# A change to a kernel

A Trainium2 kernel in raw Bass for eight cores. Each change is traced through the code before it is run; then its result is given, and at the end why.

## The inputs

From the reference program:

~~~python
kernel_name = 'mk_prb_d1_jaxref_1024_a08d0b'
def setup_inputs(seed: int = 0):
    np.random.seed(seed)
    _w = jnp.asarray
    def _L0_attn_setup():
        import jax, jax.numpy as jnp
        import numpy as np
        NUM_HEADS = 16
        PAD_ID = 0.0
        key = jax.random.key(seed)
        ks = jax.random.split(key, 9)
        B, T, C = (2, 2048, 1024)
        x = jax.random.normal(ks[0], (B, T, C), dtype=jnp.float32)
        lim = (6.0 / (C + C)) ** 0.5
        def w(k):
            return jax.random.uniform(k, (C, C), dtype=jnp.float32, minval=-lim, maxval=lim)
        def b(k):
            return jax.random.uniform(k, (C,), dtype=jnp.float32)
        return {'x': x, 'wq_w': w(ks[1]), 'wq_b': b(ks[2]), 'wk_w': w(ks[3]), 'wk_b': b(ks[4]), 'wv_w': w(ks[5]), 'wv_b': b(ks[6]), 'wo_w': w(ks[7]), 'wo_b': b(ks[8])}
    _L0_attn_in = _L0_attn_setup()
    def _L0_ffn_setup():
        import jax, jax.numpy as jnp
        import numpy as np
        B, S, D_MODEL, D_HIDDEN = (4, 2048, 1024, 4096)
        def act_quant(x):
            scale = 127.0 / jnp.clip(jnp.max(jnp.abs(x), axis=-1, keepdims=True), 1e-05)
            return jnp.clip(jnp.round(x * scale), -128, 127) / scale
        def weight_quant(w):
            scale = 1.0 / jnp.clip(jnp.mean(jnp.abs(w)), 1e-05)
            return jnp.clip(jnp.round(w * scale), -1, 1) / scale
        def bit_linear(x, w):
            xq = x + jax.lax.stop_gradient(act_quant(x) - x)
            wq = w + jax.lax.stop_gradient(weight_quant(w) - w)
            return jnp.einsum('bsd,hd->bsh', xq, wq)
        def depthwise_conv1d(x_bcl, w, b):
            y = jax.lax.conv_general_dilated(x_bcl, w, window_strides=(1,), padding=[(1, 1)], dimension_numbers=('NCH', 'OIH', 'NCH'), feature_group_count=x_bcl.shape[1])
            return y + b[None, :, None]
        key = jax.random.key(seed)
        ks = jax.random.split(key, 5)
        lim1 = 1.0 / np.sqrt(D_MODEL)
        lim2 = 1.0 / np.sqrt(D_HIDDEN)
        limc = 1.0 / np.sqrt(3.0)
        return {'x': jax.random.normal(ks[0], (B, S, D_MODEL), dtype=jnp.float32), 'w1': jax.random.uniform(ks[1], (D_HIDDEN, D_MODEL), jnp.float32, -lim1, lim1), 'conv_w': jax.random.uniform(ks[2], (D_HIDDEN, 1, 3), jnp.float32, -limc, limc), 'conv_b': jax.random.uniform(ks[3], (D_HIDDEN,), jnp.float32, -limc, limc), 'w2': jax.random.uniform(ks[4], (D_MODEL, D_HIDDEN), jnp.float32, -lim2, lim2)}
    _L0_ffn_in = _L0_ffn_setup()
    _d = {
        "L0_attn_x": _L0_attn_in["x"],
        "L0_attn_wq_w": _L0_attn_in["wq_w"],
        "L0_attn_wq_b": _L0_attn_in["wq_b"],
        "L0_attn_wk_w": _L0_attn_in["wk_w"],
        "L0_attn_wk_b": _L0_attn_in["wk_b"],
        "L0_attn_wv_w": _L0_attn_in["wv_w"],
        "L0_attn_wv_b": _L0_attn_in["wv_b"],
        "L0_attn_wo_w": _L0_attn_in["wo_w"],
        "L0_attn_wo_b": _L0_attn_in["wo_b"],
        "L0_ffn_w1": _L0_ffn_in["w1"],
        "L0_ffn_conv_w": _L0_ffn_in["conv_w"],
        "L0_ffn_conv_b": _L0_ffn_in["conv_b"],
        "L0_ffn_w2": _L0_ffn_in["w2"],
    }
    _x0 = _d["L0_attn_x"]
    _d["L0_attn_x"] = jax.random.normal(jax.random.fold_in(jax.random.key(seed), 1), (8, 2048, 1024), dtype=_x0.dtype)
    del _x0
    return _d
~~~

## The kernel

This version passes the check below. Parts that the changes do not touch are left out, as marked.

~~~python
import numpy as np
import ml_dtypes
from contextlib import ExitStack
import concourse.bass as bass
import concourse.mybir as mybir
from concourse.bass_utils import run_bass_kernel_spmd
from concourse.alu_op_type import AluOpType as OP
F32 = mybir.dt.float32
BF16 = mybir.dt.bfloat16
FP8 = mybir.dt.float8e4
AF = mybir.ActivationFunctionType
AX = mybir.AxisListType.X
T, C, H, DH, DF = 2048, 1024, 16, 64, 4096
NT = T // 128
NCH = C // 128
NJC = DF // 128
NHP = H // 2
QB = 512
NQB = T // QB
TBS = 512
NTB = T // TBS
M32 = 12582912.0
M64 = 6755399441055744.0
EPS = 1e-5
B0 = 20.0
W1CH = 32
W2CH = 32
NP = 5
NB1 = 4
def _build():
    nc = bass.Bass("TRN2", target_bir_lowering=False)
    def din(name, shape, dt=F32):
        return nc.dram_tensor(name, list(shape), dt, kind="ExternalInput").ap()
    x_d = din("x", (T, C))
    wq_d = din("wq_t", (8, 128, 1024)); wk_d = din("wk_t", (8, 128, 1024))
    wv_d = din("wv_t", (4, 128, 2048)); wo_d = din("wo_t", (C, C))
    w1_d = din("w1_t", (C, DF)); w2_d = din("w2_t", (DF, C))
    cw_d = din("cw", (128, 96)); cb_d = din("cb", (128, 32))
# ... lines 39 to 43 left out
    out_d = nc.dram_tensor("out", [T, C], F32, kind="ExternalOutput").ap()
    w1q_d = nc.dram_tensor("w1q_stage", [NJC // 2, 128, 2048], FP8, kind="Internal").ap()
    w2q_d = nc.dram_tensor("w2q_stage", [NJC // 2, 128, 2048], FP8, kind="Internal").ap()
    res_d = nc.dram_tensor("res_stage", [T, C], F32, kind="Internal").ap()
    st = ExitStack()
    E = st.enter_context
    semn, cnt = {}, {}
    def sem(name):
        if name not in semn:
            semn[name] = E(nc.semaphore(name))
            cnt[name] = 0
        return semn[name]
    def inc(name, by=1):
        sem(name); cnt[name] += by
        return cnt[name]
    def val(name):
        sem(name); return cnt[name]
    identf = E(nc.sbuf_tensor("identf_s", [128, 128], F32))
    identb = E(nc.sbuf_tensor("identb_s", [128, 128], BF16))
    ones128 = E(nc.sbuf_tensor("ones128_s", [128, 128], F32))
    bqc = E(nc.sbuf_tensor("bqc", [128, 8], F32))
    bkc = E(nc.sbuf_tensor("bkc", [128, 8], F32))
    bvc = E(nc.sbuf_tensor("bvc", [128, 8], F32))
    cws = E(nc.sbuf_tensor("cws", [128, 96], F32))
    cwe = E(nc.sbuf_tensor("cwe_s", [128, 192], F32))
    cbc = E(nc.sbuf_tensor("cbc", [128, 32], F32))
    meff = E(nc.sbuf_tensor("meff", [128, 1], F32))
    meffneg = E(nc.sbuf_tensor("meffneg", [128, 1], F32))
    keep = E(nc.sbuf_tensor("keep", [128, 16], F32))
    negm = E(nc.sbuf_tensor("negm", [128, 16], F32))
    rstd = E(nc.sbuf_tensor("rstd", [128, 16], F32))
    mvar = E(nc.sbuf_tensor("mvar", [128, 2 * 16], F32))
    mvv = mvar.ap().rearrange("p (t k) -> p t k", k=2)
    vpe = E(nc.sbuf_tensor("vpe", [128, 16], F32))
    mhalf = E(nc.sbuf_tensor("mhalf", [128, 1], F32))
    shc = E(nc.sbuf_tensor("shc", [128, 16], F32))
    bst = E(nc.sbuf_tensor("bst", [128, 2 * 12], F32))
    wsum = E(nc.sbuf_tensor("wsum", [128, 2 * 32], F32))
    sw = E(nc.sbuf_tensor("sw", [128, 2], F32))
    mw = E(nc.sbuf_tensor("mw", [128, 2], F32))
    tiny = E(nc.sbuf_tensor("tiny", [128, 16], F32))
    mx4 = E(nc.sbuf_tensor("mx4", [128, 4], F32))
    rc4 = E(nc.sbuf_tensor("rc4", [128, 4], F32))
    rden = E(nc.sbuf_tensor("rden", [128, 8], F32))
    xqT = E(nc.sbuf_tensor("xqT", [128, NCH * 2048], BF16))
    xqTv = xqT.ap().rearrange("p (c t) -> p c t", c=NCH)
    att = ExitStack()
    A = att.enter_context
    xnT = A(nc.sbuf_tensor("xnT", [128, NCH * 2048], BF16))
    xnTv = xnT.ap().rearrange("p (c t) -> p c t", c=NCH)
    wv_sb = A(nc.sbuf_tensor("wv_sb", [128, 2 * 4096], BF16))
    wqk = A(nc.sbuf_tensor("wqk", [128, 4 * 1024], BF16))
    g_xh = nc.sbuf_tensor("xhead", [128, 8 * 1024], F32); xh = g_xh.__enter__()
    g_xh.__exit__(None, None, None)
    ctx = A(nc.sbuf_tensor("ctx", [128, NCH * 2048], BF16))
    ctxv = ctx.ap().rearrange("p (c t) -> p c t", c=NCH)
    strm = A(nc.sbuf_tensor("strm", [128, 4 * 1024], F32))
    g_z8 = nc.sbuf_tensor("z8", [128, 4 * 1024], FP8); z8 = g_z8.__enter__()
    g_z8.__exit__(None, None, None)
    qbuf = A(nc.sbuf_tensor("qbuf", [128, 2 * 1024], BF16))
    kT = A(nc.sbuf_tensor("kroll", [128, 2 * 2048], BF16))
    kTv = kT.ap().rearrange("p (s t) -> p s t", s=2)
    qT = A(nc.sbuf_tensor("qT", [128, 4 * 512], BF16))
    v_sb = A(nc.sbuf_tensor("v_sb", [128, NT * H * 65], BF16))
    v_v = v_sb.ap().rearrange("p (t h d) -> p t h d", t=NT, h=H)
    probs = A(nc.sbuf_tensor("probs", [128, NP * 1024], BF16))
    cn = A(nc.sbuf_tensor("cn", [128, 2 * 512], BF16))
    cnv = cn.ap().rearrange("p (s q d) -> p s q d", s=2, q=4)
    psV = A(nc.psum_tensor("psV", [128, 1024], F32))
    psQ = A(nc.psum_tensor("psQ", [128, 1024], F32))
    psS = A(nc.psum_tensor("psS", [128, 2048], F32))
    blk = E(nc.Block())
    def on(engname, fn):
        getattr(blk, engname)(fn)
    def w_src(ch):
        if ch < W1CH:
            r, h = ch // 4, ch % 4
            return w1_d[r * 128:(r + 1) * 128, h * 1024:(h + 1) * 1024]
        return w2_d[(ch - W1CH) * 128:(ch - W1CH + 1) * 128, :]
    NW = W1CH + W2CH
    NIT = NHP * NQB
    NSTEP = NIT * NT
    HS = NT - 6
# ... lines 127 to 129 left out
    V_AT = (5, 6, 6, 7, 7, 8, 9, 9, 10, 10, 11, 12, 13, 14, 15, 16)
    for ti in range(NT):
        head_after.setdefault(V_AT[ti], []).append(("v", ti, 0))
    head_after = {i: head_after.get(i, []) for i in range(NT + 1)}
    for i in range(1, NT + 1):
        jobs += head_after[i]
    strm_items = []
    for n in range(NT):
        strm_items += [("w", ch) for ch in range(4 * n, 4 * n + 4)] + [("x", n)]
    strm_items.insert(strm_items.index(("x", NT - 1)), ("m", 0))
    strm_items += [("gap", 0)] + [("z", ch) for ch in range(NW)]
    part_us = {"w": [1.2], "x": [0.9, 1.2, 0.5, 1.8], "m": [0.3], "gap": [14.0],
               "z": [0.8, 0.8, 0.9]}
    evac_us = {"k": 0.75, "q": 0.75, "v": 0.5, "t": 0.75, "x": 0.65, "m": 1.0}
    norm_us = 1.3
    n_pieces = {"k": 8, "q": 8, "v": 8, "t": 1, "x": 1, "m": 1}
    last_piece = {k: n - 1 for k, n in n_pieces.items()}
    piece_cost = {"k": 1.0, "q": 1.0, "v": 0.55, "t": 0.3, "x": 0.3, "m": 0.5}
    evac_steps = {"k": 2, "q": 2, "v": 2, "t": 2, "x": 2, "m": 2}
    cap_full = [1.2, 2.4, 2.4, 0.6, 0.6] + [1.8] * 11
    cap_less = [1.0, 2.0, 2.0, 0.4, 0.4] + [1.2] * 11
    due = {}
    for it in range(NIT):
        hp, s0 = it // NQB, it * NT
        big = [("v", (2 * it + m) % NT, 1 + (2 * it + m) // NT) for m in range(2)
               if 2 * it + m < 3 * NT]
        if hp < NHP - 1:
            big.insert(0, ("k", hp + 1, it % NQB))
        if it < NIT - 2:
            big.insert(1 if it >= 4 else 0, ("q", it + 2, 0))
        for m, job in enumerate(big):
            due[job] = max(HS + 1, s0 + (0, 4, 8, 10)[m])
        if it >= 1:
            due[("t", it - 1, 0)] = s0 + 5
    def place_jobs():
        pieces = {i: [] for i in range(NSTEP)}
        wait_list = sorted(due, key=lambda jb: due[jb])
        free_at, last = [HS + 2, HS + 2], 1
        cur, nxt, credit = None, 0, 0
        for step in range(HS, NSTEP):
            cap = cap_full if step < 25 * NT else cap_less
            credit = min(credit + cap[step % NT], 2.3)
            while credit > 0.3:
                ready = [jb for jb in wait_list if due[jb] <= step]
                small = [jb for jb in ready if jb[0] in "txm"]
                big = [jb for jb in ready if jb[0] in "kqv"]
                free = [b for b in (1 - last, last) if free_at[b] <= step]
                if cur is not None and small and n_pieces[cur[0]] - nxt >= 3 and (
                        free_at[1 - bank[cur]] <= step):
                    job, p, b = small[0], 0, 1 - bank[cur]
                elif cur is not None:
                    job, p, b = cur, nxt, bank[cur]
                elif free and ready:
                    job, p, b = (big or small)[0], 0, free[0]
                else:
# ... lines 185 to 190 left out
                if p == n_pieces[job[0]] - 1:
                    free_at[b] = step + evac_steps[job[0]]
                    cur = None if job == cur else cur
                else:
                    cur, nxt = job, p + 1
        assert cur is None and not wait_list, (cur, wait_list)
        return pieces
    bank = {j: n % 2 for n, j in enumerate(jobs)}
    step_pieces = place_jobs()
    room = []
    for i in range(NSTEP):
        used = sum(evac_us[j[0]] for j, p in step_pieces[i] if p == last_piece[j[0]])
        used += norm_us if i % NT == 1 and i >= NT else 0
        room.append(1.1 - used)
    room_at, acc = [], 0.0
    for i in range(NSTEP):
        acc = max(0.0, acc + room[i]) if HS + 2 <= i < NSTEP - 40 else acc
        room_at.append(max(acc, room_at[-1] if i else 0.0))
    total_us = sum(sum(part_us[k]) for k, _ in strm_items)
    step_strm = {i: [] for i in range(NSTEP)}
    ready_x, ready_m = {}, 0
    acc = 0.0
    for kind, n in strm_items:
        for part, us in enumerate(part_us[kind]):
            pos = acc / total_us * room_at[-1]
            i = next(i for i in range(NSTEP) if room_at[i] > pos)
            if kind != "gap":
                step_strm[i].append((kind, n, part))
            if kind == "x" and part == 3:
                ready_x[n] = i
            if kind == "m":
# ... lines 222 to 226 left out
    step_pieces = place_jobs()
    first_z = min(i for i in range(NSTEP) for e in step_strm[i] if e[0] == "z")
    done_at = {jb: step for step in range(NSTEP) for jb, p in step_pieces[step]}
    assert done_at[("m", 0, 0)] < first_z and done_at[("x", NT - 1, 1)] < first_z
    assert all(done_at[("q", it, 0)] < it * NT - 2 for it in range(2, NIT))
    assert all(done_at[("k", hp, b)] < hp * 64 + 4 * b - 2 for hp in range(1, NHP) for b in range(4))
    assert all(done_at[("v", ti, q)] < q * 128 + ti - 1 for q in range(1, 4) for ti in range(NT))
    step_jobs = {i: [j for j, p in step_pieces[i] if p == last_piece[j[0]]] for i in range(NSTEP)}
    for i in range(NSTEP):
        jobs += step_jobs[i]
    bank[("t", NIT - 1, 0)] = 1 - bank[jobs[-1]]
    jobs.append(("t", NIT - 1, 0))
    jidx = {j: n for n, j in enumerate(jobs)}
    prev_in_bank = {j: max((n for n, e in enumerate(jobs[:jidx[j]]) if bank[e] == bank[j]),
                           default=None) for j in jobs}
    NJOB = len(jobs)
    J_QKV = max(n for n, j in enumerate(jobs) if j[0] in "kqv") + 1
    J_X = max(n for n, j in enumerate(jobs) if j[0] == "x") + 1
    pv_at = {i: [] for i in range(HS, NSTEP + 1)}
    for g in range(HS - 1, NSTEP):
        late = {0: 2, 1: 1, 2: 1}.get(g % NT, 0)
        pv_at[g + 1 + late].append(g)
    def slot(j):
        n = bank[j]
        return psQ[:, n * 512:(n + 1) * 512]
    loads = [e for e in strm_items if e[0] in "wxz"]
    lidx = {e: n for n, e in enumerate(loads)}
    def strm_slot(e):
        b = lidx[e] % 4
        return strm[:, b * 1024:(b + 1) * 1024]
    def a_sync(q):
        for i in range(NT):
            b = i % 8
            if i >= 8:
                q.wait_ge(sem("ln_x"), i - 7)
            q.dma_start(out=xh[:, b * 1024:(b + 1) * 1024],
                        in_=x_d[i * 128:(i + 1) * 128, :]).then_inc(sem(f"x_l{b}"), 16)
        def z_store(ch):
            b = ch % 4
            q.wait_ge(sem("wqv"), ch + 1)
            src = z8[:, b * 1024:(b + 1) * 1024]
            if ch < W1CH:
                r, h = ch // 4, ch % 4
                dst = w1q_d[h * 4:(h + 1) * 4, :, r * 256:(r + 1) * 256].rearrange(
                    "j p m -> p j m")
                src = src.rearrange("p (j m) -> p j m", j=4)
            else:
                m = ch - W1CH
                dst = w2q_d[m // 2, :, (m % 2) * 1024:(m % 2 + 1) * 1024]
            q.dma_start(out=dst, in_=src).then_inc(sem(f"wqst{b}"), 16)
        for n, (kind, m) in enumerate(loads):
            b = n % 4
            if n >= 4:
                q.wait_ge(sem("sm_done"), n - 3)
            src = x_d[m * 128:(m + 1) * 128, :] if kind == "x" else w_src(m)
            q.dma_start(out=strm[:, b * 1024:(b + 1) * 1024],
                        in_=src).then_inc(sem(f"sm_l{b}"), 16)
            if n >= 4 and loads[n - 4][0] == "z":
                z_store(loads[n - 4][1])
        for ch in range(NW - 4, NW):
            z_store(ch)
    on("sync", a_sync)
    WQST = 16 * (NW // 4)
    def a_gload(g):
        g.memset(mhalf[:], -0.5).then_inc(sem("gh"), 1)
        g.wait_ge(sem("gh"), 1)
        g.wait_ge(sem("x_l0"), 16)
        g.dma_start(out=wqk[:, 1024:2048], in_=wk_d[0]).then_inc(sem("wk_l0"), 16)
        for i in range(NT):
            g.wait_ge(sem("ln_v"), i + 1)
            g.tensor_scalar(vpe[:, i:i + 1], mvv[:, i, 1:2], EPS, None,
                            OP.add).then_inc(sem("ln_a"), 1)
            g.tensor_scalar(negm[:, i:i + 1], mvv[:, i, 0:1], -1.0, None,
                            OP.mult).then_inc(sem("ln_n"), 1)
            g.wait_ge(sem("ln_a"), i + 1)
            g.tensor_tensor(rstd[:, i:i + 1], vpe[:, i:i + 1], mhalf[:],
                            OP.pow).then_inc(sem("ln_r"), 1)
            g.wait_ge(sem("ln_n"), i + 1)
# ... lines 305 to 307 left out
            g.tensor_scalar(qbuf[:, (i % 2) * 1024:(i % 2 + 1) * 1024],
                            xh[:, (i % 8) * 1024:(i % 8 + 1) * 1024],
                            negm[:, i:i + 1], rstd[:, i:i + 1],
                            OP.add, OP.mult).then_inc(sem("ln_x"), 1)
            if i == 0:
                g.dma_start(out=wqk[:, 0:1024], in_=wq_d[0]).then_inc(sem("wq_l0"), 16)
                g.dma_start(out=wv_sb[:, 0:2048], in_=wv_d[0]).then_inc(sem("wv_l0"), 16)
        for dst, src in [(bvc[:], bv_d[:]), (cws[:], cw_d[:]), (cbc[:], cb_d[:]),
                         (cwe[:], cwe_d[:]), (identf[:], idf_d[:]),
                         (ones128[:], ones128_d[:])]:
            g.dma_start(out=dst, in_=src).then_inc(sem("cst"), 16)
        g.dma_start(out=wqk[:, 3072:4096], in_=wk_d[1]).then_inc(sem("wk_l1"), 16)
        g.dma_start(out=wqk[:, 2048:3072], in_=wq_d[1]).then_inc(sem("wq_l1"), 16)
        for n in range(1, 4):
            g.dma_start(out=wv_sb[:, n * 2048:(n + 1) * 2048], in_=wv_d[n]).then_inc(
                sem(f"wv_l{n}"), 16)
        for hp in range(2, NHP):
            o = (hp % 2) * 2048
            g.wait_ge(sem("pq_pe"), jidx[("k", hp - 2, 3)] + 1)
            g.wait_ge(sem("pq_pe"), jidx[("q", 4 * (hp - 2) + 3, 0)] + 1)
            g.dma_start(out=wqk[:, o + 1024:o + 2048], in_=wk_d[hp]).then_inc(
                sem(f"wk_l{hp % 2}"), 16)
            g.dma_start(out=wqk[:, o:o + 1024], in_=wq_d[hp]).then_inc(
                sem(f"wq_l{hp % 2}"), 16)
    on("gpsimd", a_gload)
    def a_scalar_consts(s):
        s.dma_start(out=identb[:], in_=idb_d[:]).then_inc(sem("cstb"), 16)
        for dst, src in [(bqc[:], bq_d[:]), (bkc[:], bk_d[:])]:
            s.dma_start(out=dst, in_=src).then_inc(sem("cstq"), 16)
    on("scalar", a_scalar_consts)
    CST = 16 * 6
    def a_scalar(s):
        def tile_evac(i):
            for half in range(2):
                n = 2 * i + half
                s.wait_ge(sem("ln_t"), n + 1)
                s.activation(out=xnTv[:, 4 * half:4 * half + 4, i * 128:(i + 1) * 128],
                             in_=psS[:, 1024 + half * 512:1536 + half * 512].rearrange(
                                 "p (c t) -> p c t", c=4),
                             func=AF.Identity).then_inc(sem("ln_e"), 1)
        def exps(i):
            s.wait_ge(sem("p_s"), i + 1)
            if i >= NP:
                s.wait_ge(sem("p_pv"), i - NP + 1)
            b = 0 if i < HS else i % 2
            s.activation(out=probs[:, (i % NP) * 1024:(i % NP + 1) * 1024],
                         in_=psS[:, b * 1024:(b + 1) * 1024],
                         func=AF.Exp, scale=0.125, bias=-B0).then_inc(sem("p_e"), 1)
# ... lines 356 to 360 left out
        tile_evac(NT - 1)
        for i in range(NT - 7, NSTEP):
            exps(i)
    on("scalar", a_scalar)
    def a_tensor(t):
# ... lines 366 to 379 left out
        def piece(job, p):
            kind, a, b = job
            if p == 0 and prev_in_bank[job] is not None:
                t.wait_ge(sem("pq_ev"), prev_in_bank[job] + 1)
            ps = slot(job)
# ... lines 385 to 392 left out
            elif kind == "q":
                hp, qb = a // NQB, a % NQB
                if p == 0:
                    t.wait_ge(sem(f"wq_l{hp % 2}"), 16 * (hp // 2 + 1))
                    if hp == 0:
                        t.wait_ge(sem("ln_e"), 8 * (qb + 1))
# ... lines 399 to 425 left out
        def scores(g):
# ... lines 427 to 430 left out
            elif g == HS:
                t.wait_ge(sem("ln_e"), 2 * NT)
                t.wait_ge(sem("p_e"), HS)
            elif g > HS:
                t.wait_ge(sem("p_e"), g - 1)
# ... lines 436 to 438 left out
            if it % NQB == 0 and kc % 4 == 0:
                t.wait_ge(sem("pq_ev"), jidx[("k", hp, kc // 4)] + 1)
            for hh in range(2):
                rows = slice(64 * hh, 64 * hh + 64)
# ... lines 443 to 447 left out
        def pv(g):
# ... lines 449 to 451 left out
            if it % NQB == 0:
                t.wait_ge(sem("pq_ev"), jidx[("v", kc, hp // 2)] + 1)
            for hh in range(2):
                if kc == 0 and it >= 1:
# ... lines 456 to 483 left out
    def a_vector(v):
        v.memset(tiny[:, 4:5], 1.0).then_inc(sem("p0v"), 1)
        v.wait_ge(sem("p0v"), 1)
        v.tensor_scalar(tiny[:, 0:1], tiny[:, 4:5], 2.0 ** -30, 1.0,
                        OP.add, OP.subtract).then_inc(sem("p0v"), 1)
        v.wait_ge(sem("p0v"), 2)
        v.tensor_scalar(tiny[:, 1:2], tiny[:, 0:1], 2.0 ** 30, None,
                        OP.mult).then_inc(sem("p0v"), 1)
        v.wait_ge(sem("p0v"), 3)
        v.tensor_scalar(meff[:], tiny[:, 1:2], M64, M32,
                        OP.mult, OP.add).then_inc(sem("p0v"), 1)
        v.wait_ge(sem("p0v"), 4)
        v.tensor_scalar(meffneg[:], meff[:], -1.0, None, OP.mult).then_inc(sem("p0v"), 1)
        v.wait_ge(sem("p0v"), 5)
        dv = [0]
        def dep(instr):
            instr.then_inc(sem("dv"), 1)
            dv[0] += 1
        def stats(i):
            b = i % 8
            c = lambda j, k: bst[:, (i % 2) * 12 + j:(i % 2) * 12 + k]
            xt = xh[:, b * 1024:(b + 1) * 1024]
            v.wait_ge(sem(f"x_l{b}"), 16 * (i // 8 + 1))
            v.bn_stats(c(0, 6), xt[:, 0:512])
            dep(v.bn_stats(c(6, 12), xt[:, 512:1024]))
            v.wait_ge(sem("dv"), dv[0])
            dep(v.bn_aggr(mvar[:, 2 * i:2 * i + 2], c(0, 12)))
            v.wait_ge(sem("dv"), dv[0])
            v.tensor_scalar(keep[:, i:i + 1], xt[:, 0:1], mvar[:, 2 * i:2 * i + 1], 0.0,
                            OP.subtract, OP.not_equal).then_inc(sem("ln_v"), 1)
        def evac(job):
            kind, a, b = job
            ps = slot(job)
            v.wait_ge(sem("pq_pe"), jidx[job] + 1)
            if kind == "k":
                if a >= 2:
                    v.wait_ge(sem("p_s"), 64 * (a - 1))
                v.tensor_scalar(kTv[:, a % 2, b * 512:(b + 1) * 512], ps, bkc[:, a:a + 1], None,
                                OP.add).then_inc(sem("pq_ev"), 1)
            elif kind == "q":
                hp, o = a // NQB, (a % 4) * 512
                if a >= 4:
                    v.wait_ge(sem("p_s"), NT * (a - 3))
                v.tensor_scalar(qT[:, o:o + 512], ps, bqc[:, hp:hp + 1], None,
                                OP.add).then_inc(sem("pq_ev"), 1)
            elif kind == "v":
                ev = v.tensor_scalar(v_v[:, a, 4 * b:4 * b + 4, 0:64],
                                ps[:, 0:256].rearrange("p (h d) -> p h d", h=4),
                                keep[:, a:a + 1], None, OP.mult)
                if b == 0:
                    v.tensor_copy(v_v[:, a, :, 64:65],
                                  keep[:, a:a + 1].unsqueeze(1).to_broadcast([128, H, 1])
                                  ).then_inc(sem("pq_ev"), 1)
                else:
                    ev.then_inc(sem("pq_ev"), 1)
            elif kind == "t":
                hp, qb = a // NQB, a % NQB
                v.tensor_scalar(ctxv[:, hp, qb * 512:(qb + 1) * 512], ps, bvc[:, hp:hp + 1], None,
                                OP.add).then_inc(sem("pq_ev"), 1)
            elif kind == "x":
                v.tensor_copy(xqTv[:, 4 * b:4 * b + 4, a * 128:(a + 1) * 128],
                              ps.rearrange("p (c t) -> p c t", c=4)).then_inc(sem("pq_ev"), 1)
            else:
                v.tensor_scalar(mw[:], ps[:, 0:2], 1.0 / (C * DF), 1e-5,
                                OP.mult, OP.max).then_inc(sem("pq_ev"), 1)
                v.wait_ge(sem("pq_ev"), jidx[job] + 1)
                v.reciprocal(sw[:], mw[:])
                v.tensor_scalar(cws[:], cws[:], mw[:, 0:1], None, OP.mult)
                v.tensor_scalar(cwe[:], cwe[:], mw[:, 0:1], None,
                                OP.mult).then_inc(sem("wmv"), 1)
        def norm(it):
            s2 = it % 2
            v.wait_ge(sem("p_pv"), NT * (it + 1))
            if it >= 2:
                v.wait_ge(sem("pq_pe"), jidx[("t", it - 2, 0)] + 1)
            dep(v.reciprocal(rden[:].rearrange("p (h q) -> p h q", h=2),
                             psV.ap().rearrange("p (h c) -> p h c", h=2)[:, :, 64:260:65]))
            for hh in range(2):
                acc_v = psV[:, hh * 512:hh * 512 + 260].rearrange("p (q d) -> p q d", q=4)
                v.wait_ge(sem("dv"), dv[0])
                v.tensor_tensor(cnv[:, s2, :, hh * 64:(hh + 1) * 64], acc_v[:, :, 0:64],
                                rden[:, 4 * hh:4 * hh + 4].unsqueeze(2).to_broadcast([128, 4, 64]),
                                OP.mult).then_inc(sem("cn_w"), 1)
        def strm_wait(e):
            n = lidx[e]
            v.wait_ge(sem(f"sm_l{n % 4}"), 16 * (n // 4 + 1))
        def strm_task(kind, n, part):
            if kind == "w":
                strm_wait((kind, n))
                v.reduce_sum(wsum[:, n:n + 1], strm_slot((kind, n)), axis=AX,
                             apply_absolute_value=True).then_inc(sem("sm_done"), 1)
            elif kind == "x":
                xt = strm_slot((kind, n))
                if part == 0:
                    strm_wait((kind, n))
                    v.tensor_scalar(xt, xt, negm[:, n:n + 1], rstd[:, n:n + 1],
                                    OP.add, OP.mult).then_inc(sem("xq_a"), 1)
                elif part == 1:
                    v.wait_ge(sem("xq_a"), 2 * n + 1)
                    dep(v.reduce_max(tiny[:, 5:6], xt, axis=AX, apply_absolute_value=True))
                elif part == 2:
                    v.wait_ge(sem("dv"), dv[0])
                    dep(v.tensor_scalar(tiny[:, 7:8], tiny[:, 5:6], 1e-5, 1.0 / 127.0,
                                        OP.max, OP.mult))
                    v.wait_ge(sem("dv"), dv[0])
                    dep(v.reciprocal(tiny[:, 9:10], tiny[:, 7:8]))
                else:
                    v.wait_ge(sem("dv"), dv[0])
                    v.tensor_scalar(xt, xt, tiny[:, 9:10], meff[:, 0:1],
                                    OP.mult, OP.add).then_inc(sem("xq_a"), 1)
                    v.wait_ge(sem("xq_a"), 2 * n + 2)
                    if n < 2:
                        v.wait_ge(sem("ln_t"), 2 * NT)
                    else:
                        v.wait_ge(sem("pq_pe"), jidx[("x", n - 2, 1)] + 1)
                    xqv = v.tensor_scalar(qbuf[:, (n % 2) * 1024:(n % 2 + 1) * 1024], xt,
                                          meffneg[:, 0:1], tiny[:, 7:8], OP.add, OP.mult)
                    xqv.then_inc(sem("xq_w"), 1)
                    v.engine_nop().then_inc(sem("sm_done"), 1)
            elif kind == "m":
                v.wait_ge(sem("sm_done"), lidx[("w", NW - 1)] + 1)
                v.reduce_sum(tiny[:, 2:3], wsum[:, 0:W1CH], axis=AX)
                v.reduce_sum(tiny[:, 3:4], wsum[:, W1CH:NW], axis=AX).then_inc(sem("ws_r"), 1)
            else:
                wt = strm_slot((kind, n))
                if part == 0:
                    strm_wait((kind, n))
                    v.wait_ge(sem("wmv"), 1)
                    sc = sw[:, 0:1] if n < W1CH else sw[:, 1:2]
                    v.tensor_scalar(wt, wt, sc, 1.0, OP.mult, OP.min).then_inc(sem("wz"), 1)
                elif part == 1:
                    v.wait_ge(sem("wz"), 2 * n + 1)
                    v.tensor_scalar(wt, wt, -1.0, meff[:, 0:1],
                                    OP.max, OP.add).then_inc(sem("wz"), 1)
                else:
                    v.wait_ge(sem("wz"), 2 * n + 2)
                    if n < 4:
                        v.wait_ge(sem("pq_pe"), J_X)
                    else:
                        v.wait_ge(sem(f"wqst{n % 4}"), 16 * (n // 4))
                    v.tensor_scalar(z8[:, (n % 4) * 1024:(n % 4 + 1) * 1024], wt,
                                    meffneg[:, 0:1], None, OP.add, saturate=False).then_inc(
                                        sem("wqv"), 1)
                    v.engine_nop().then_inc(sem("sm_done"), 1)
        for i in range(NT + 4):
            if i < NT:
                stats(i)
            if i == 3:
                v.wait_ge(sem("cstq"), 16 * 2)
            if 3 <= i:
                for job in head_after[i - 3]:
                    evac(job)
        v.wait_ge(sem("cst"), CST)
        for i in range(HS, NSTEP):
            it, s = divmod(i, NT)
            if s == 1 and it >= 1:
                norm(it - 1)
            for kind, n, part in step_strm[i]:
                strm_task(kind, n, part)
            for job in step_jobs[i]:
                evac(job)
# ... lines 645 to 648 left out
    psA = E(nc.psum_tensor("psA", [128, 2048], F32))
    psC = E(nc.psum_tensor("psC", [128, 1536], F32))
    psX = E(nc.psum_tensor("psX", [128, 512], F32))
    NHR = 52
    NHQ = 4
    NB2 = 6
    LAG = 7
    LAG_END = 10
    NPAIR = (NTB - 1) * NJC
    NM2 = NPAIR + NJC
    R_END = NPAIR - LAG_END
# ... lines 660 to 666 left out
    NPT = 12
    m1_after = [range(2 + (5 * ti + 1) // 2, 2 + (5 * ti + 6) // 2) for ti in range(NPT)]
    assert m1_after[NPT - 1].stop == NJC
    g_wo = nc.sbuf_tensor("wo_bf", [128, 8 * 1024], BF16); wo_bf = g_wo.__enter__()
    g_wo.__exit__(None, None, None)
    hq = E(nc.sbuf_tensor("hq", [128, NHQ * 512], BF16))
    w2q_sb = E(nc.sbuf_tensor("w2q_sb", [128, NB2 * 2048], FP8))
    xarea = E(nc.sbuf_tensor("xarea", [128, 4 * 1024], F32))
# ... lines 675 to 677 left out
    w1q_sb = E(nc.sbuf_tensor("w1q_sb", [128, NB1 * 2048], FP8))
    ab = E(nc.sbuf_tensor("ab", [128, 4 * 512], F32))
    u_sb = E(nc.sbuf_tensor("u_sb", [128, 3 * 512], F32))
    shb_sb = E(nc.sbuf_tensor("shb_sb", [128, 512], F32))
    h_act = E(nc.sbuf_tensor("h_act", [128, NHR * 512], F32))
    amw = E(nc.sbuf_tensor("amw", [128, 2 * 512], F32))
    dg = amw[:, 512:1024]
    edge = E(nc.sbuf_tensor("edge", [128, NJC * 6], F32))
    def mbank(g):
        return psC[:, (g % 3) * 512:(g % 3) * 512 + 512]
    def gbank(k, j):
        if k == 2 * NTB - 1:
            return psX[:, 0:512] if j == 3 else psC[:, j * 512:(j + 1) * 512]
        return psA[:, j * 512:(j + 1) * 512]
    def h_slot(g):
        return (g + 16) % NHR
    def h_unit(r):
        if r >= NPAIR:
            o = h_slot(r) * 512
            return h_act[:, o:o + 512]
        tb, half, p = r // 32, (r % 32) // 16, r % 16
        o = h_slot(tb * NJC + 2 * p) * 512
        return h_act[:, o:o + 1024].rearrange("p (j t) -> p j t", j=2)[
            :, :, half * 256:(half + 1) * 256]
    def shb_unit(r):
        if r >= NPAIR:
            return shb_sb[:]
        half = (r % 32) // 16
        return shb_sb[:, half * 256:(half + 1) * 256].unsqueeze(1).to_broadcast([128, 2, 256])
    def hq_unit(r):
        o = (r % NHQ) * 512
        if r >= NPAIR:
            return hq[:, o:o + 512]
        return hq[:, o:o + 512].rearrange("p (j t) -> p j t", j=2)
    def w2_load_of(r):
        return r if r < NPAIR else NPAIR + (r - NPAIR) // 2
    def w2_step_after(n):
        return n + 1 if n < NPAIR else NPAIR + 2 * (n - NPAIR) + 2
    NW2 = NPAIR + NJC // 2
    def p5_gload(g):
        g.wait_ge(sem("pq_pe"), J_QKV)
        for cc in range(NCH):
            g.dma_start(out=wo_bf[:, cc * 1024:(cc + 1) * 1024],
                        in_=wo_d[cc * 128:(cc + 1) * 128, :]).then_inc(sem("pj_wo"), 16)
            inc("pj_wo", 16)
    on("gpsimd", p5_gload)
    PJWO = val("pj_wo")
    def p5_gpsimd(g):
        g.wait_ge(sem("pj_bob"), 16)
        for ti in range(NT):
            b = ti % 3
            g.wait_ge(sem(f"pj_xl{b}"), 16 * (ti // 3 + 1))
            g.tensor_tensor(xb[:, b * 1024:(b + 1) * 1024],
                            xb[:, b * 1024:(b + 1) * 1024], bob,
                            OP.add).then_inc(sem("pj_xb"), 1)
        for r in range(NM2):
            g.wait_ge(sem("f_chs"), min(r // NJC, NTB - 1) + 1)
            if r >= 2:
                g.wait_ge(sem("f_q"), r - 1)
            g.tensor_tensor(h_unit(r), h_unit(r), shb_unit(r), OP.mult).then_inc(sem("f_qa"), 1)
    on("gpsimd", p5_gpsimd)
    def p5_scalar(s):
        s.wait_ge(sem("wqv"), NW)
        for b in range(4):
            s.wait_ge(sem(f"wqst{b}"), WQST)
# ... lines 743 to 768 left out
        def silu_one(tb, jc):
            g = tb * NJC + jc
            s.wait_ge(sem("f_cv"), g + 1)
            if g >= NHR:
                tp, jp = divmod(g - NHR, NJC)
                s.wait_ge(sem("f_q"), 32 * tp + 16 + jp // 2 + 1)
            o = h_slot(g) * 512
            s.activation(out=h_act[:, o:o + 512], in_=u_sb[:, (g % 3) * 512:(g % 3 + 1) * 512],
                         func=AF.Silu, bias=cbc[:, jc:jc + 1]).then_inc(sem("f_si"), 1)
        def abs_one(tb, jc):
            g = tb * NJC + jc
            s.wait_ge(sem("f_si"), g + 1)
            if g >= 4:
                s.wait_ge(sem("f_am"), g // 2 - 1)
            o = h_slot(g) * 512
            s.activation(out=ab[:, (g % 4) * 512:(g % 4 + 1) * 512], in_=h_act[:, o:o + 512],
                         func=AF.Abs).then_inc(sem("f_ab"), 1)
        def scale_rows(tb):
            s.wait_ge(sem("f_chb"), tb + 1)
            if tb >= 1:
                s.wait_ge(sem("f_qa"), tb * NJC)
            s.activation(out=shb_sb[:], in_=psX[:, 0:512],
                         func=AF.Identity).then_inc(sem("f_chs"), 1)
        NG = NTB * NJC
# ... lines 793 to 804 left out
    def p5_tensor(t):
        def proj(ti):
            for co in range(2):
                n = ti * 2 + co
                if n >= 4:
                    t.wait_ge(sem("pj_ev"), n - 3)
                for cc in range(NCH):
                    mm = t.matmul(psA[:, (n % 4) * 512:(n % 4) * 512 + 512],
                                  ctxv[:, cc, ti * 128:(ti + 1) * 128],
                                  wo_bf[:, cc * 1024 + co * 512:cc * 1024 + (co + 1) * 512],
                                  start=(cc == 0), stop=(cc == NCH - 1))
                mm.then_inc(sem("pj_o"), 1)
# ... lines 817 to 838 left out
        def mm2_one(k, r, j, jc, col):
            o = (r % NHQ) * 512 + col
            w = (w2_load_of(r) % NB2) * 2048 + (jc % 2) * 1024 + (j % 2) * 512
            return t.matmul(gbank(k, j), hq[:, o:o + 128], w2q_sb[:, w:w + 512],
                            start=(jc == 0), stop=(jc == NJC - 1))
        def w2_wait(r):
            n = w2_load_of(r)
            t.wait_ge(sem(f"f_w2l{n % NB2}"), 16 * (n // NB2 + 1))
# ... lines 847 to 863 left out
        def chain_max(tb):
            t.wait_ge(sem("f_cha"), tb + 1)
            if tb >= 1:
                t.wait_ge(sem("f_chs"), tb)
            for j in range(4):
                mm = t.transpose(psX[:, j * 128:(j + 1) * 128],
                                 amw[:, j * 128:(j + 1) * 128], identf[:])
            mm.then_inc(sem("f_cht"), 1)
        def chain_rows(tb):
            t.wait_ge(sem("f_chd"), 4 * (tb + 1))
            for j in range(4):
                mm = t.matmul(psX[:, j * 128:(j + 1) * 128], ones128[:],
                              dg[:, j * 128:(j + 1) * 128], start=True, stop=True)
            mm.then_inc(sem("f_chb"), 1)
        t.wait_ge(sem("p_e"), NSTEP)
        mm1(0, 0)
        j_t = ("t", NIT - 1, 0)
# ... lines 881 to 949 left out
    def p5_vector(v):
        v.wait_ge(sem("wmv"), 1)
        def evac(ti):
            b = ti % 3
            for co in range(2):
                n = ti * 2 + co
                v.wait_ge(sem("pj_o"), n + 1)
                v.wait_ge(sem("pj_xb"), ti + 1)
                dst = xb[:, b * 1024 + co * 512:b * 1024 + (co + 1) * 512]
                v.tensor_tensor(dst, psA[:, (n % 4) * 512:(n % 4) * 512 + 512], dst,
                                OP.add).then_inc(sem("pj_ev"), 1)
        def conv(tb, jc):
            g = tb * NJC + jc
            ub = g % 3
            ps = mbank(g)
            ua = u_sb[:, ub * 512:(ub + 1) * 512]
            v.wait_ge(sem("f_c1"), g + 1)
            v.scalar_tensor_tensor(ua[:, 1:512], ps[:, 0:511], cws[:, jc * 3:jc * 3 + 1],
                                   ua[:, 1:512], OP.mult, OP.add).then_inc(sem("f_o2"), 1)
            v.wait_ge(sem("f_o2"), g + 1)
            v.scalar_tensor_tensor(ua[:, 0:511], ps[:, 1:512], cws[:, jc * 3 + 2:jc * 3 + 3],
                                   ua[:, 0:511], OP.mult, OP.add).then_inc(sem("f_cv"), 1)
        def amax(tb, p):
            n = tb * 16 + p
            v.wait_ge(sem("f_ab"), 2 * n + 2)
            pair = ab[:, (n % 2) * 1024:(n % 2 + 1) * 1024]
            if p == 0:
                if tb >= 1:
                    v.wait_ge(sem("f_chb"), tb)
                v.tensor_copy(amw[:], pair).then_inc(sem("f_am"), 1)
            else:
                v.wait_ge(sem("f_am"), n)
                v.tensor_tensor(amw[:], amw[:], pair, OP.max).then_inc(sem("f_am"), 1)
        def amax_fold(tb):
            v.wait_ge(sem("f_am"), 16 * tb + 16)
            v.tensor_tensor(amw[:, 0:512], amw[:, 0:512], amw[:, 512:1024],
                            OP.max).then_inc(sem("f_cha"), 1)
        def chain(tb):
            v.wait_ge(sem("f_cht"), tb + 1)
            v.reduce_max(mx4[:], psX[:, 0:512].rearrange("p (j t) -> p j t", j=4),
                         axis=AX).then_inc(sem("f_v"), 1)
            v.wait_ge(sem("f_v"), 4 * tb + 1)
            v.tensor_scalar(mx4[:], mx4[:], 1e-5, None, OP.max).then_inc(sem("f_v"), 1)
            v.wait_ge(sem("f_v"), 4 * tb + 2)
            v.reciprocal(rc4[:], mx4[:]).then_inc(sem("f_v"), 1)
            v.tensor_scalar(shc[:, tb * 4:tb * 4 + 4], mx4[:], 1.0 / 127.0, mw[:, 1:2],
                            OP.mult, OP.mult).then_inc(sem("f_v"), 1)
            v.wait_ge(sem("f_v"), 4 * tb + 4)
            for j in range(4):
                v.tensor_scalar(dg[:, j * 128:(j + 1) * 128], identf[:], rc4[:, j:j + 1],
                                127.0, OP.mult, OP.mult).then_inc(sem("f_chd"), 1)
        def rnd(r):
            v.wait_ge(sem("f_qa"), r + 1)
            if r >= NHQ:
                v.wait_ge(sem("f_m2"), r - NHQ + 1)
            v.tensor_scalar(hq_unit(r), h_unit(r), meff[:, 0:1], meffneg[:, 0:1],
                            OP.add, OP.add).then_inc(sem("f_q"), 1)
        def finals(k):
            tb, half = k // 2, k % 2
            for j in range(4):
# ... lines 1010 to 1020 left out
                v.scalar_tensor_tensor(osl, gbank(k, j), shc[:, ti:ti + 1], osl,
                                       OP.mult, OP.add).then_inc(sem("f_fin"), 1)
        def edges(jc):
            v.wait_ge(sem("f_m1"), jc + 1)
            v.tensor_tensor(edge[:, jc * 6:jc * 6 + 6], psX[:, jc * 6:jc * 6 + 6],
                            cwe[:, jc * 6:jc * 6 + 6], OP.mult).then_inc(sem("f_e"), 1)
        for ti in range(NPT + 1):
            for jc in (m1_after[ti - 1] if ti >= 1 else range(2)):
# ... lines 1029 to 1071 left out
    def p5_sync(q):
        def x_load(ti):
            b = ti % 3
            if ti >= 3:
                q.wait_ge(sem(f"pj_st{b}"), 16 * (ti // 3))
            q.dma_start(out=xb[:, b * 1024:(b + 1) * 1024],
                        in_=x_d[ti * 128:(ti + 1) * 128, :]).then_inc(sem(f"pj_xl{b}"), 16)
        def res_store(ti):
            b = ti % 3
            q.wait_ge(sem("pj_ev"), 2 * ti + 2)
            q.dma_start(out=res_d[ti * 128:(ti + 1) * 128, :],
                        in_=xb[:, b * 1024:(b + 1) * 1024]).then_inc(sem(f"pj_st{b}"), 16)
            inc(f"pj_st{b}", 16)
        def w1_load(n):
            b = n % NB1
            if n >= NB1:
                q.wait_ge(sem("f_m1"), 2 * (n - NB1) + 2)
            q.dma_start(out=w1q_sb[:, b * 2048:(b + 1) * 2048],
                        in_=w1q_d[n % (NJC // 2)]).then_inc(sem(f"f_w1l{b}"), 16)
        def w2_load(n):
            if n >= NB2:
                q.wait_ge(sem("f_m2"), w2_step_after(n - NB2))
            q.dma_start(out=w2q_sb[:, (n % NB2) * 2048:(n % NB2 + 1) * 2048],
                        in_=w2q_d[n % 16]).then_inc(sem(f"f_w2l{n % NB2}"), 16)
        def xr_load(k):
            for m in range(2):
                b = (k % 2) * 2 + m
                if k >= 2:
                    q.wait_ge(sem(f"f_st{b}"), 16 * (k // 2))
                ti = 2 * k + m
                q.dma_start(out=xo[:, b * 1024:(b + 1) * 1024],
                            in_=res_d[ti * 128:(ti + 1) * 128, :]).then_inc(sem(f"f_xl{b}"), 16)
        def out_store(k):
            for m in range(2):
                b = (k % 2) * 2 + m
                ti = 2 * k + m
                q.wait_ge(sem("f_fin"), 4 * k + 2 * m + 2)
                q.dma_start(out=out_d[ti * 128:(ti + 1) * 128, :],
                            in_=xo[:, b * 1024:(b + 1) * 1024]).then_inc(sem(f"f_st{b}"), 16)
                inc(f"f_st{b}", 16)
        q.wait_ge(sem("pq_pe"), J_QKV)
        q.dma_start(out=bob, in_=bob_d[:]).then_inc(sem("pj_bob"), 16)
        for ti in range(3):
            x_load(ti)
        q.wait_ge(sem("wqv"), NW)
        for b in range(4):
            q.wait_ge(sem(f"wqst{b}"), WQST)
# ... lines 1119 to 1164 left out
_NC_CACHE = [None]
def kernel(L0_attn_x, L0_attn_wq_w, L0_attn_wq_b, L0_attn_wk_w, L0_attn_wk_b,
# ... lines 1167 to 1170 left out
    def colswizzle(w, nb, bw):
        wt = np.asarray(w, dtype=np.float32).T
        return np.ascontiguousarray(
            wt.reshape(8, 128, nb, bw).transpose(2, 1, 0, 3).reshape(nb, 128, 8 * bw))
# ... lines 1175 to 1186 left out
    cwe = f32(np.tile(cw.reshape(128, 32, 3)[:, :, (0, 2)], (1, 1, 3)).reshape(128, 192))
# ... lines 1188 to 1202 left out
~~~

## The check

Each version is built for the chip and then run in the instruction-level simulator with its race detector on. The run must end, and the outputs must be finite and agree with the reference within bounds. A version can fail by a data race, a semaphore race, a deadlock, NaN or inf, wrong values, a read of memory that it has not written, or a refusal by the build. The simulator fills memory that was never written with NaN and refuses most reads of bytes that still belong to an earlier tile. The race detector takes semaphore waits and drains, with what follows from them, as order. Queue order serves between TensorE's matmuls and transposes, except in the row-tile case below; on another engine it does not order a compute instruction's write after an earlier compute instruction's read, whatever the distance. It also counts as data races, when nothing orders them, two engines on one PSUM bank and 32-partition quadrant, reads included; two matmuls from different row tiles of one tiling mode into one bank and quadrant; and two Pool instructions in which different Q7 cores both read or both write the same 16 partitions, the cores being counted from each operand's start partition. A wait on an engine's compute instruction covers its earlier compute instructions. Most reads of SBUF or PSUM bytes last written under another tensor's name are refused, padding included.

## Change 1, to the kernel above

~~~diff
--- before.py
+++ after.py
@@ -26,6 +26,7 @@
 W1CH = 32
 W2CH = 32
 NP = 5
+NS = 4
 NB1 = 4
 def _build():
     nc = bass.Bass("TRN2", target_bir_lowering=False)
@@ -79,7 +80,8 @@
     shc = E(nc.sbuf_tensor("shc", [128, 16], F32))
     bst = E(nc.sbuf_tensor("bst", [128, 2 * 12], F32))
     wsum = E(nc.sbuf_tensor("wsum", [128, 2 * 32], F32))
-    sw = E(nc.sbuf_tensor("sw", [128, 2], F32))
+    hpos = E(nc.sbuf_tensor("hpos", [128, 2], F32))
+    hneg = E(nc.sbuf_tensor("hneg", [128, 2], F32))
     mw = E(nc.sbuf_tensor("mw", [128, 2], F32))
     tiny = E(nc.sbuf_tensor("tiny", [128, 16], F32))
     mx4 = E(nc.sbuf_tensor("mx4", [128, 4], F32))
@@ -97,10 +99,11 @@
     g_xh.__exit__(None, None, None)
     ctx = A(nc.sbuf_tensor("ctx", [128, NCH * 2048], BF16))
     ctxv = ctx.ap().rearrange("p (c t) -> p c t", c=NCH)
-    strm = A(nc.sbuf_tensor("strm", [128, 4 * 1024], F32))
+    strm = A(nc.sbuf_tensor("strm", [128, NS * 1024], F32))
     g_z8 = nc.sbuf_tensor("z8", [128, 4 * 1024], FP8); z8 = g_z8.__enter__()
     g_z8.__exit__(None, None, None)
     qbuf = A(nc.sbuf_tensor("qbuf", [128, 2 * 1024], BF16))
+    below = A(nc.sbuf_tensor("below", [128, 1024], BF16))
     kT = A(nc.sbuf_tensor("kroll", [128, 2 * 2048], BF16))
     kTv = kT.ap().rearrange("p (s t) -> p s t", s=2)
     qT = A(nc.sbuf_tensor("qT", [128, 4 * 512], BF16))
@@ -138,8 +141,8 @@
         strm_items += [("w", ch) for ch in range(4 * n, 4 * n + 4)] + [("x", n)]
     strm_items.insert(strm_items.index(("x", NT - 1)), ("m", 0))
     strm_items += [("gap", 0)] + [("z", ch) for ch in range(NW)]
-    part_us = {"w": [1.2], "x": [0.9, 1.2, 0.5, 1.8], "m": [0.3], "gap": [14.0],
-               "z": [0.8, 0.8, 0.9]}
+    part_us = {"w": [1.2], "x": [0.0, 1.2, 0.5, 1.8], "m": [0.3], "gap": [14.0],
+               "z": [0.8, 1.2]}
     evac_us = {"k": 0.75, "q": 0.75, "v": 0.5, "t": 0.75, "x": 0.65, "m": 1.0}
     norm_us = 1.3
     n_pieces = {"k": 8, "q": 8, "v": 8, "t": 1, "x": 1, "m": 1}
@@ -252,7 +255,7 @@
     loads = [e for e in strm_items if e[0] in "wxz"]
     lidx = {e: n for n, e in enumerate(loads)}
     def strm_slot(e):
-        b = lidx[e] % 4
+        b = lidx[e] % NS
         return strm[:, b * 1024:(b + 1) * 1024]
     def a_sync(q):
         for i in range(NT):
@@ -275,15 +278,15 @@
                 dst = w2q_d[m // 2, :, (m % 2) * 1024:(m % 2 + 1) * 1024]
             q.dma_start(out=dst, in_=src).then_inc(sem(f"wqst{b}"), 16)
         for n, (kind, m) in enumerate(loads):
-            b = n % 4
-            if n >= 4:
-                q.wait_ge(sem("sm_done"), n - 3)
+            b = n % NS
+            if n >= NS:
+                q.wait_ge(sem("sm_done"), n - NS + 1)
             src = x_d[m * 128:(m + 1) * 128, :] if kind == "x" else w_src(m)
             q.dma_start(out=strm[:, b * 1024:(b + 1) * 1024],
                         in_=src).then_inc(sem(f"sm_l{b}"), 16)
-            if n >= 4 and loads[n - 4][0] == "z":
-                z_store(loads[n - 4][1])
-        for ch in range(NW - 4, NW):
+            if n >= NS and loads[n - NS][0] == "z":
+                z_store(loads[n - NS][1])
+        for ch in range(NW - NS, NW):
             z_store(ch)
     on("sync", a_sync)
     WQST = 16 * (NW // 4)
@@ -321,7 +324,13 @@
         for n in range(1, 4):
             g.dma_start(out=wv_sb[:, n * 2048:(n + 1) * 2048], in_=wv_d[n]).then_inc(
                 sem(f"wv_l{n}"), 16)
-        for hp in range(2, NHP):
+        def x_norm(n):
+            xt = strm_slot(("x", n))
+            m = lidx[("x", n)]
+            g.wait_ge(sem(f"sm_l{m % NS}"), 16 * (m // NS + 1))
+            g.tensor_scalar(xt, xt, negm[:, n:n + 1], rstd[:, n:n + 1],
+                            OP.add, OP.mult).then_inc(sem("xq_n"), 1)
+        def wqk_load(hp):
             o = (hp % 2) * 2048
             g.wait_ge(sem("pq_pe"), jidx[("k", hp - 2, 3)] + 1)
             g.wait_ge(sem("pq_pe"), jidx[("q", 4 * (hp - 2) + 3, 0)] + 1)
@@ -329,6 +338,14 @@
                 sem(f"wk_l{hp % 2}"), 16)
             g.dma_start(out=wqk[:, o:o + 1024], in_=wq_d[hp]).then_inc(
                 sem(f"wq_l{hp % 2}"), 16)
+        wqk_at = {max(done_at.get(("k", hp, 3), 0), done_at.get(("q", 4 * hp + 3, 0), 0)): hp + 2
+                  for hp in range(NHP - 2)}
+        for i in range(HS, NSTEP):
+            for kind, n, part in step_strm[i]:
+                if kind == "x" and part == 0:
+                    x_norm(n)
+            if i in wqk_at:
+                wqk_load(wqk_at[i])
     on("gpsimd", a_gload)
     def a_scalar_consts(s):
         s.dma_start(out=identb[:], in_=idb_d[:]).then_inc(sem("cstb"), 16)
@@ -547,7 +564,8 @@
                 v.tensor_scalar(mw[:], ps[:, 0:2], 1.0 / (C * DF), 1e-5,
                                 OP.mult, OP.max).then_inc(sem("pq_ev"), 1)
                 v.wait_ge(sem("pq_ev"), jidx[job] + 1)
-                v.reciprocal(sw[:], mw[:])
+                v.tensor_scalar(hpos[:], mw[:], 0.5, None, OP.mult)
+                v.tensor_scalar(hneg[:], mw[:], -0.5, None, OP.mult)
                 v.tensor_scalar(cws[:], cws[:], mw[:, 0:1], None, OP.mult)
                 v.tensor_scalar(cwe[:], cwe[:], mw[:, 0:1], None,
                                 OP.mult).then_inc(sem("wmv"), 1)
@@ -566,7 +584,7 @@
                                 OP.mult).then_inc(sem("cn_w"), 1)
         def strm_wait(e):
             n = lidx[e]
-            v.wait_ge(sem(f"sm_l{n % 4}"), 16 * (n // 4 + 1))
+            v.wait_ge(sem(f"sm_l{n % NS}"), 16 * (n // NS + 1))
         def strm_task(kind, n, part):
             if kind == "w":
                 strm_wait((kind, n))
@@ -574,12 +592,8 @@
                              apply_absolute_value=True).then_inc(sem("sm_done"), 1)
             elif kind == "x":
                 xt = strm_slot((kind, n))
-                if part == 0:
-                    strm_wait((kind, n))
-                    v.tensor_scalar(xt, xt, negm[:, n:n + 1], rstd[:, n:n + 1],
-                                    OP.add, OP.mult).then_inc(sem("xq_a"), 1)
-                elif part == 1:
-                    v.wait_ge(sem("xq_a"), 2 * n + 1)
+                if part == 1:
+                    v.wait_ge(sem("xq_n"), n + 1)
                     dep(v.reduce_max(tiny[:, 5:6], xt, axis=AX, apply_absolute_value=True))
                 elif part == 2:
                     v.wait_ge(sem("dv"), dv[0])
@@ -587,11 +601,11 @@
                                         OP.max, OP.mult))
                     v.wait_ge(sem("dv"), dv[0])
                     dep(v.reciprocal(tiny[:, 9:10], tiny[:, 7:8]))
-                else:
+                elif part == 3:
                     v.wait_ge(sem("dv"), dv[0])
                     v.tensor_scalar(xt, xt, tiny[:, 9:10], meff[:, 0:1],
                                     OP.mult, OP.add).then_inc(sem("xq_a"), 1)
-                    v.wait_ge(sem("xq_a"), 2 * n + 2)
+                    v.wait_ge(sem("xq_a"), n + 1)
                     if n < 2:
                         v.wait_ge(sem("ln_t"), 2 * NT)
                     else:
@@ -606,24 +620,24 @@
                 v.reduce_sum(tiny[:, 3:4], wsum[:, W1CH:NW], axis=AX).then_inc(sem("ws_r"), 1)
             else:
                 wt = strm_slot((kind, n))
+                side = 0 if n < W1CH else 1
+                zt = z8[:, (n % 4) * 1024:(n % 4 + 1) * 1024]
                 if part == 0:
                     strm_wait((kind, n))
                     v.wait_ge(sem("wmv"), 1)
-                    sc = sw[:, 0:1] if n < W1CH else sw[:, 1:2]
-                    v.tensor_scalar(wt, wt, sc, 1.0, OP.mult, OP.min).then_inc(sem("wz"), 1)
-                elif part == 1:
-                    v.wait_ge(sem("wz"), 2 * n + 1)
-                    v.tensor_scalar(wt, wt, -1.0, meff[:, 0:1],
-                                    OP.max, OP.add).then_inc(sem("wz"), 1)
+                    if n >= 1:
+                        v.wait_ge(sem("wqv"), n)
+                    v.tensor_scalar(below[:], wt, hneg[:, side:side + 1], None,
+                                    OP.is_lt).then_inc(sem("wz"), 1)
                 else:
-                    v.wait_ge(sem("wz"), 2 * n + 2)
+                    v.wait_ge(sem("wz"), n + 1)
                     if n < 4:
                         v.wait_ge(sem("pq_pe"), J_X)
                     else:
                         v.wait_ge(sem(f"wqst{n % 4}"), 16 * (n // 4))
-                    v.tensor_scalar(z8[:, (n % 4) * 1024:(n % 4 + 1) * 1024], wt,
-                                    meffneg[:, 0:1], None, OP.add, saturate=False).then_inc(
-                                        sem("wqv"), 1)
+                    v.scalar_tensor_tensor(zt, wt, hpos[:, side:side + 1], below[:],
+                                           OP.is_gt, OP.subtract, saturate=False).then_inc(
+                                               sem("wqv"), 1)
                     v.engine_nop().then_inc(sem("sm_done"), 1)
         for i in range(NT + 4):
             if i < NT:
~~~

### Trace

1. The diff in order.
- `NS = 4` is added. It replaces the literal 4 in `strm`, `strm_slot`, `a_sync` and `strm_wait`.
- `sw` [128,2] becomes `hpos` and `hneg`. `below` [128,1024] BF16 is allocated between `qbuf` and `kT`.
- `part_us`: x part 0 costs 0.0, and z has two parts instead of three.
- Pool gains `x_norm` (new semaphore `xq_n`). `wqk_load` moves from a plain loop to steps chosen by `wqk_at`.
- The "m" evac writes `hpos` and `hneg` instead of `sw`.
- DVE x part 0 is gone, and `xq_a` counts one per tile.
- The z task becomes a compare into `below`, then a `scalar_tensor_tensor` into `z8`.

2. NS arithmetic. With 4, load 0 goes to slot 0 with no wait. Load 4 waits `sm_done` >= 1 and load 79 waits 76, as before. The final stores are chunks 60..63. The load loop reaches n = 143, the last z load, and stores up to the chunk at n = 139, which is z 59. The tail therefore completes the set and nothing moves.

3. Space, in bytes per partition. The attention tensors come to 32768+16384+8192+32768+16384+4096+2048+8192+4096+33280+10240+2048 = 170496. Adding `xqT` 32768 and about 3620 of small tensors gives about 206900. The Trainium skill puts usable SBUF at about 208 KiB, or 212992. About 6 KB remains, more than padding of some thirty small tensors would take.

4. Overlays. `z8` is 4096 bytes freed before `qbuf`, also 4096, so `below` starts past both. `xh` and `ctx` are 32768 each and do not move. What shifts by 2048 is `kT`, `qT`, `v_sb`, `probs` and `cn` against the second-phase tensors.
From the attention base, `h_act` covers 57344..163840, `amw` runs to 167936 and `edge` to 168704. `below` lies at 110592..112640, exactly h slot 26, first written by silu g = 10. `p5_scalar` opens with `s.wait_ge(sem("wqv"), NW)`, and `wqv` 64 comes from the last instruction that reads `below`.
`kT` now sits in slots 27..30, and `probs` at 158208..168448. Could `edge` be written while the last pv still reads `probs`? `edges` runs on DVE after the attention part. The end of `a_vector` is left out; a final `norm` there would wait `p_pv` for every step. `amw` already lay over the tail of `probs` before the shift, so this ordering was already needed. The printed lines show no new failure.

5. The schedule. The stream total falls from 321.5 to 275.1 us, so positions spread by about 1.17. The x parts still number 4, and `ready_x` still triggers on part 3. A tile's four w plus its x scale from 9.2 to (4.8+3.5)*1.17 = 9.7, and the gap from 14 to 16.4. The assert that "m" and the last x precede `first_z` therefore gets more room in that term. `place_jobs` is partly left out, so the asserts cannot be computed here. x parts 0 and 1 share one position and hence one step, provided the omitted lines advance `acc` by `us`.

6. `x_norm` data order. For x 0, load index 4, slot 0, Pool waits `sm_l0` >= 32, after the second load of slot 0. It rewrites `xt` and increments `xq_n` to 1; DVE part 1 waits 1. For x 7, index 39, slot 3, Pool waits `sm_l3` >= 160. For x 15, index 79, it waits 320.
The next load into the slot needs `sm_done`, given only after part 3 of that tile, which follows `xq_n`. No later increment of `sm_l` can therefore precede Pool's wait. `negm` and `rstd` are Pool's own, read by each core on its own 16 partitions. The head loop waits `ln_n`; the `ln_r` wait would fall in left-out lines 305 to 307. All operands are SBUF, so Pool may touch them.

7. Could Pool's single queue deadlock? At step i the code issues `x_norm` before `wqk_load`. Suppose Pool sits in `wqk_load` keyed at step i: it waits for a PE job finishing at step i. That job needs evacs and stream parts of steps no later than i, whose `x_norm` calls were already issued. DVE within a step does the stream before `evac(job)`, the same direction. `x_norm` itself needs a load that waits on `sm_done` four items back, an earlier DVE item.
Keys: for hp 0 the q job is ("q",3,0), due at it = 1, so step 16 or later; for hp 5 it is q 23. Each key is governed by a different q, about 64 steps apart, so none collides, and six loads 2..7 are issued. Weights for k of hp+2 are due near it = 4(hp+1), and the key lies near it = 4hp+1, well before. `done_at` is built before `a_gload`. The cycle does not form.

8. Removed DVE part 0. Its wait `xq_a` 2n+1 also covered the previous tile's final op reading `tiny[:, 7:8]`. Is the rewrite of `tiny[:, 7:8]` still ordered? Part 2 first waits `dv` on `reduce_max`, issued after that op; a wait covers earlier instructions of the engine. `tiny[:, 5:6]` is read by the part 2 op, whose `dv` is waited before the next tile. The in-place write of part 3 follows `dv` waits past `reduce_max`. With one increment per tile, `xq_a` n+1 is exact: 1, 8, 16 for n = 0, 7, 15.

9. `hpos`/`hneg`. Both read `mw` after the `pq_ev` wait, and z waits `wmv` 1 on a later op, which covers them. Column 0 serves w1 and column 1 w2, matching `side`. Printed lines no longer use `sw`.

10. z order. n = 0 writes `below`, `wz` = 1, and part 1 waits 1. n = 1 waits `wqv` 1 before overwriting `below`. n = 31 waits `wqv` 31 and `wz` 32; n = 63 waits 63 and 64. `z8` slot reuse keeps `wqst` 16*(n//4), 240 for n = 63, and n < 4 keeps `J_X`. The strm slot is released by `engine_nop`, after the second reader.

11. z values. (w > m/2) minus (w < -m/2) gives 1, 0 or -1. round(w/m) clipped agrees, and an exact half rounds to even 0, which the strict compares also give. Argument order matches other `scalar_tensor_tensor` calls: in0, scalar, in1, op0, op1. Both tensor inputs start at partition 0, so the quadrant hazard the Trainium skill describes for VectorE does not arise. BF16 holds 0 and 1 exactly, and fp8 holds -1, 0, 1. Whether the builder takes `saturate` on this instruction is not shown; the printed use is on `tensor_scalar`.

12. Weighing. No data race, cycle or value fault was found. What remains is the builder's acceptance of the new call, the schedule asserts and the left-out lines. The riskiest new access is Pool's in-place write to `strm`, closed by `v.wait_ge(sem("xq_n"), n + 1)` and the `sm_l` wait. The forecast is a pass.

Verdict before the run: it passes the check (chance of passing: 83 in 100).

### Result

The version passed the check. It also gave the right result on a Trainium2 chip.

## Why change 1 passed

A near version failed with a data race:

~~~text
RaceCondition: Single-core race (core 0)
WRITE(below) without proper synchronization with prior op READ(below) which is DVE instruction #434, but this WRITE is only synchronized with DVE instructions through #432.
Prior Instruction I-11436 : DVE TensorScalarPtr out=[dt.float8e4@z8_set:[[4096, 128], [1, 1024]]] in=[dt.float32@strm_set:[[4096, 128], [1, 1024]], dt.float32@hpos_set:[[2, 128], [1, 1]], dt.bfloat16@below_set:[[1024, 128], [1, 1024]]] op0=AluOpType.is_gt reverse0=False op1=AluOpType.subtract reverse1=False apply_transpose=False is_tensor_scalar_addr=False is_scalar_tensor_tensor=True is_tensor_tensor_scan=False negate_second_output=False  update:S[wqv]++1
[cut]
~~~

From that version to this one:

~~~diff
--- before.py
+++ after.py
@@ -626,4 +626,6 @@
                     strm_wait((kind, n))
                     v.wait_ge(sem("wmv"), 1)
+                    if n >= 1:
+                        v.wait_ge(sem("wqv"), n)
                     v.tensor_scalar(below[:], wt, hneg[:, side:side + 1], None,
                                     OP.is_lt).then_inc(sem("wz"), 1)
~~~

The easiest place to break is `below`, a single 1024-column buffer that every z chunk rewrites. Chunk n writes it with `v.tensor_scalar(below[:], wt, hneg[:, side:side + 1], ...)`, and chunk n-1 read it with `v.scalar_tensor_tensor(zt, wt, hpos[:, side:side + 1], below[:], ...)`. Both are on DVE.

The check's stated rule decides: off TensorE, queue order does not order a compute instruction's write after an earlier compute instruction's read, whatever the distance. Only a wait or a drain does, and no drain is printed here. `v.wait_ge(sem("wz"), n + 1)` orders the read after the write, but not the next write after the read.

The line that holds is `v.wait_ge(sem("wqv"), n)` under `if n >= 1`. The reader itself increments `wqv`, so count n means that chunk n-1's read has ended. The near version lacks just those two lines. Its message reports `WRITE(below)` against `READ(below)`, DVE instruction #434, synchronized only through #432. The reader, I-11436, takes `below_set` and updates `S[wqv]++1`, the very count now awaited. The writer's own line is cut from the message, but the code has only one instruction that writes `below`, the `is_lt` compare, so the writer is a later chunk's compare.

Pool's in-place `x_norm` holds through `sm_l` before it and `xq_n` after it. This version passed the simulator and the chip. Whether the near version would harm a chip was not run.

The trace in hindsight. The forecast was right. Step 10 decided it: chunk 1 waits `wqv` 1 before overwriting `below`, and chunk 63 waits 63, which is the order that the near version lacked. Recounted, the `xq_a` 2n+1 wait that step 8 gives to part 0 stood in part 1, on part 0's increment. Step 12 ranked Pool's write to `strm` as riskiest; the near failure came from `below`, which step 10 had closed. The result settles step 11's doubt over `saturate` on `scalar_tensor_tensor`, step 5's asserts and step 3's space. Step 4 (end of `a_vector`), step 5 (`place_jobs`), step 6 (the `ln_r` wait) and step 7 (jobs' own waits) rested partly on left-out lines; the pass bears them out for this version.

To carry over. When a change adds a single-buffered scratch tile that one DVE instruction writes and a later one reads in a loop, look for a wait or an explicit drain in two places: before the read, and before the next write, where a wait has to show the read complete, as one on the increment of the reader or of a later DVE compute instruction does.
